# A selective-scan sequence block with a routed expert layer

A Trainium2 kernel in raw Bass, and a series of changes to it. Each change is traced through the code, then its result is given.

The kernel runs a selective-scan block over 4 sequences of 1024 tokens and passes the tokens through a routed expert layer. Each engine has its own program; only semaphores order them, and Sync first adds the credits listed in `CREDITS`. After setup Pool, Scalar, Vector and PE walk `batches`, with 32 slots per batch, 16 units for each of two halves. In a slot PE replicates rows into `bank_d` and `bank_u`, the Scalar engine takes the exponential in `bank_d`, Vector multiplies into `dbu` and scans into `hst`, Pool and Vector multiply by `crep` into the eight-slot `ch_` ring, and PE sums groups of four units in `bank_y`. The 39 expert tiles are spread over the slots of the first three batches, the last of them ending in the first slots of the fourth, and in the last batch Pool gathers their rows into `gat`, which shares `wst`, and Vector combines them into `acc`.

## The inputs

The reference program's inputs, by name, type and shape:

~~~text
L0_attn_x: float32 [4, 1024, 128]
L0_attn_in_proj_w: float32 [256, 128]
L0_attn_in_proj_b: float32 [256]
L0_attn_conv_w: float32 [128, 1, 4]
L0_attn_conv_b: float32 [128]
L0_attn_x_proj_w: float32 [96, 128]
L0_attn_x_proj_b: float32 [96]
L0_attn_dt_proj_w: float32 [128, 64]
L0_attn_dt_proj_b: float32 [128]
L0_attn_A_log: float32 [1, 16]
L0_attn_D_param: float32 [128]
L0_attn_out_proj_w: float32 [128, 128]
L0_attn_out_proj_b: float32 [128]
L0_attn_skip_proj_w: float32 [128, 128]
L0_attn_skip_proj_b: float32 [128]
L0_ffn_rms_w: float32 [128]
L0_ffn_gate_w: float32 [8, 128]
L0_ffn_W1: float32 [8, 128, 512]
L0_ffn_b1: float32 [8, 512]
L0_ffn_W2: float32 [8, 512, 128]
L0_ffn_b2: float32 [8, 128]
~~~

## The kernel

This version passes the check below. Parts that the changes do not touch are left out, as marked.

~~~python
from contextlib import ExitStack
import concourse.bass as bass
from concourse import mybir
F32 = mybir.dt.float32
BF16 = mybir.dt.bfloat16
I32 = mybir.dt.int32
ALU = mybir.AluOpType
ACT = mybir.ActivationFunctionType
AX_X = mybir.AxisListType.X
P = 128
B, T, D = 4, 1024, 128
N = 16
K = 4
R = 64
E, F = 8, 512
L = 512
HALVES = T // L
CH = B * HALVES
BPC = L // P
NB = CH * BPC
EC = P // N
UNITS = D // EC
UB = UNITS * HALVES
QUADS = 4
FC = F // P
TILES = NB + E - 1
TPB = TILES // (B - 1)
assert TPB * (B - 1) == TILES
LN_EPS, RMS_EPS = 1e-5, 1e-6
SOFTPLUS_CUT = 30.0
ROOT_MAGIC = float(0x5F3759DF)
RING_B, RING_P = 4, 8
GAT = 4 * F // P
AHEAD = 2
HEAD = 4
assert HEAD <= UNITS
DVE_P = {15, 31}
DVE_P_LAST = {15, 31, 14, 30, 5, 7, 9, 11, 13, 17, 19, 21, 23, 25, 27, 29}
assert all(w >= HEAD for w in DVE_P | DVE_P_LAST)
SLOT_HIDDEN = (4, 6, 8, 10, 12, 14, 17, 20, 22, 24, 26, 29, 32)
SLOT_DOWN = (7, 9, 11, 13, 15, 19, 21, 23, 25, 27, 30, 33, 35)
SLOT_TURN = (HEAD,) + SLOT_HIDDEN[:-1]
SLOT_GATE = SLOT_HIDDEN[1:] + (34,)
assert len(SLOT_HIDDEN) == len(SLOT_DOWN) == TPB and max(SLOT_DOWN) < UB + HEAD
def tiles_at(slots, b, w, first_one, last):
    if w < HEAD:
        return [] if first_one else [(b - 1, i) for i in range(TPB) if slots[i] == w + UB]
    return [] if last else [(b, i) for i in range(TPB) if slots[i] == w]
SLOT_HI, SLOT_REST, SLOT_MID, SLOT_LO, SLOT_STORE, SLOT_STACK = 0, 1, 3, 4, 6, 8
SLOT_B, SLOT_C = (4, 5), (5, 9)
SLOTS_SUM = (6, 10, 14)
SLOT_SUM_LAST, SLOT_PROJECT = 0, 2
def batches(engine, slot):
    for w in range(HEAD):
        slot(0, w, True, False)
    with engine.Fori(0, B - 1) as b:
        for w in range(HEAD, UB):
            slot(b, w, False, False)
        for w in range(HEAD):
            slot(b + 1, w, False, False)
    for w in range(HEAD, UB):
        slot(B - 1, w, False, True)
FIRST_GATHER, EXTRA_GATHER, GATHER_LAG = 6, 17, 3
def gathers(w):
    def until(v):
        return min(NB, sum(1 + (x in DVE_P_LAST and x >= EXTRA_GATHER) for x in range(FIRST_GATHER, v)))
    return list(range(until(w), until(w + 1)))
def combines(w):
    def until(v):
        return min(NB, sum(len(gathers(x)) for x in range(0, v - GATHER_LAG)))
    return list(range(until(w), until(w + 1)))
def before(units, w):
    return sum(1 for x in units if x < w)
def block_program(nc, x, w_in, w_x, w_dt, w_out, w_skip, w_gate, w_exp, b1b2, cols, out_b2,
                  ident_in, strict_in, sel_in, blocksel_in, red_in, first_in, tile_in, out):
    pool_units = [w for w in range(UB) if w not in DVE_P]
    pool_last = [w for w in range(UB) if w not in DVE_P_LAST]
    NP, ND = len(pool_units), len(DVE_P)
    with ExitStack() as ctx:
        def sb(name, shape, dt=F32):
            return ctx.enter_context(nc.sbuf_tensor(name, shape, dt))
        def sem(name):
            return ctx.enter_context(nc.semaphore(name))
        acc = sb("acc", [P, NB, D])
        dd = sb("dd", [P, CH, 2, L])
        xc = sb("xc", [P, CH, L])
        sres = sb("sres", [P, CH, L])
        hst = sb("hst", [P, UNITS, L])
        xr = hst[:, UNITS // 2:UNITS, :].rearrange("p u (j d) -> p (u j) d", d=D)
        dbu = sb("dbu", [P, RING_B, L])
        ch_ = sb("ch", [P, RING_P, L])
        brep = sb("brep", [P, HALVES, L])
        crep = sb("crep", [P, HALVES, L])
        parts = sb("parts", [P, 3, 2 * L], BF16)
        rest = sb("rest", [P, 2 * L])
        stack = sb("stack", [P, HALVES, 4, 2, L], BF16)
        y1 = sb("y1", [P, L])
        yg = sb("yg", [P, L])
        wst = sb("wst", [P, 2, 2 * F])
        b1st = sb("b1st", [3 * FC, 2, P], BF16)
        b2st = sb("b2st", [3, 2, D], BF16)
        blocksel = sb("blocksel", [3 * FC, F], BF16)
        xs = sb("xs", [P, 2, D])
        xsT = sb("xsT", [P, P])
        th = sb("th", [P, F])
        hid = sb("hid", [P, 2, F])
        ysb = sb("ysb", [P, 2, D])
        xin = [dbu[:, 0:2, :].rearrange("p a l -> p (a l)")[:, 0:L + K - 1],
               dbu[:, 2:4, :].rearrange("p a l -> p (a l)")[:, 0:L + K - 1]]
        xn = xr
        conv = [ch_[:, i, :] for i in range(2)]
        low = [ch_[0:R, 2 + i, :] for i in range(2)]
        gat = wst[:, :, :].rearrange("p s (j d) -> p (s j) d", d=D)
        ident = sb("ident", [P, P])
        strict = sb("strict", [P, P])
        ones = sb("ones", [P, P])
        sel = sb("sel", [P, P], BF16)
        red = sb("red", [P, 4, 32])
        win = sb("win", [P, 2 * D])
        wx = sb("wx", [P, R + 2 * P])
        wdt = sb("wdt", [R, D])
        wout = sb("wout", [P, D])
        wsg = sb("wsg", [P, D + E])
        col = sb("col", [P, 10 + K])
        lowb, rms, cw = col[0:R, 8:9], col[:, 9:10], col[:, 10:10 + K]
        ob = sb("ob", [2, D])
        bias_rep = sb("bias_rep", [P, D])
        nega = sb("nega", [P, 2])
        onesb = sb("onesb", [3, P], BF16)
        bb = wst[0:E, :, :].rearrange("p s f -> p (s f)")[:, 0:3 * (F + D)].rearrange("p (k f) -> p k f", k=3)
        bbp = crep[0:E, :, :].bitcast(BF16).rearrange("p h t -> p (h t)")[:, 0:3 * (F + D)].rearrange("p (k f) -> p k f", k=3)
        stats = sb("stats", [P, NB, 6])
        mv = sb("mv", [P, NB, 2])
        sm = sb("sm", [P, 12, NB])
        rt = hst[:, 2:5, :].rearrange("p u l -> p (u l)").rearrange("p (k e j) -> p k e j", k=6, e=E)
        first = sb("first", [P, E, NB])
        cnt = sb("cnt", [P, 6, E])
        cnti = sb("cnti", [P, E], I32)
# ... lines 139 to 146 left out
        bank = [ctx.enter_context(nc.psum_tensor(f"bank{i}", [P, 512], F32)) for i in range(8)]
        bank_d, bank_u, bank_y, bank_h, bank_m, bank_f = bank[0:2], bank[2:4], bank[4], bank[5], bank[6], bank[7]
        rows_in = nc.dram_tensor("rows_in", [TILES * P, D], F32, kind="Internal").ap()
        rows_out = nc.dram_tensor("rows_out", [TILES * P, D], F32, kind="Internal").ap()
        bias_parts = nc.dram_tensor("bias_parts", [E, 3, F + D], BF16, kind="Internal").ap()
        part_rows = nc.dram_tensor("part_rows", [D, 3, 2, L], BF16, kind="Internal").ap()
# ... lines 153 to 164 left out
        parts_stored = sem("parts_stored")
        stack_in = sem("stack_in")
        out_stored = sem("out_stored")
        const_made = sem("const_made")
# ... lines 169 to 211 left out
        repu = sem("repu")
        exped = sem("exped")
        mulb = sem("mulb")
        scanned = sem("scanned")
        pool_p = sem("pool_p")
        dve_p = sem("dve_p")
        reduced = sem("reduced")
        y1_made = sem("y1_made")
        yg_made = sem("yg_made")
# ... lines 221 to 229 left out
        crep_ready = sem("crep_ready")
        xs_turned = sem("xs_turned")
        xs_copied = sem("xs_copied")
        hidden = sem("hidden")
        tanh_made = sem("tanh_made")
        gated = sem("gated")
        down = sem("down")
        ys_copied = sem("ys_copied")
        combined = sem("combined")
        GATE_CONSTS = [(ident, ident_in), (wsg[:, D:], w_gate), (col, cols)]
        PROJ_CONSTS = [(win, w_in), (wsg[:, 0:D], w_skip), (ob, out_b2)]
        CONSTS = [(bb[:, 0, :], b1b2), (wx, w_x), (wdt, w_dt), (wout, w_out), (strict, strict_in), (rest[:, 0:P], sel_in),
                  (rest[0:3 * FC, P:P + F], blocksel_in),
                  (red, red_in), (first, first_in), (tilec, tile_in)]
        x_blocks = x.rearrange("b (n p) d -> p (b n) d", p=P)
        out_blocks = out.rearrange("b (n p) d -> p (b n) d", p=P)
        BANKS, GROUPS, SLOTS = 2, 2, 2
        CREDITS = [(scanned, BANKS), (mulb, BANKS), (reduced, GROUPS), (down, SLOTS), (hidden, SLOTS), (xs_turned, SLOTS),
                   (gated, 1), (acc_added, 2),
                   (y1_made, 1), (ys_copied, 1), (pool_p, NP), (dve_p, ND), (ys_stored[0], 16), (ys_stored[1], 16)]
        def dd_of(c):
            if isinstance(c, int):
                return dd[:, c, :, :].rearrange("p w t -> p (w t)")
            return dd[:, bass.ds(c, 1), :, :].rearrange("p a w t -> p (a w t)")
        def row_of(tile, c):
            if isinstance(c, int):
                return tile[:, c, :]
            return tile[:, bass.ds(c, 1), :].rearrange("p a t -> p (a t)")
        def skip_banks(c):
            return (4, 7) if c % 2 else (2, 3)
        def blocks_of(c):
            if isinstance(c, int):
                return acc[:, BPC * c:BPC * c + BPC, :]
            return acc[:, bass.ds(c * BPC, BPC), :]
        block = ctx.enter_context(nc.Block())
        @block.sync
        def _(sp):
            for credited, n in CREDITS:
                sp.sem_inc(credited, n)
            for c in range(CH):
# ... lines 270 to 286 left out
            def store_parts(c):
                sp.wait_ge(lo_made, c + 1)
                if not (isinstance(c, int) and c == 0):
                    sp.wait_ge(repd, UNITS * (c - 1) + 1)
                    sp.wait_ge(repu, UNITS * (c - 1) + 1)
                sp.dma_start(part_rows.rearrange("d k w t -> d (k w t)"),
                             parts[:, :, :].rearrange("p k t -> p (k t)")).then_inc(parts_stored, 16)
            def load_stack(c, h):
                sp.wait_ge(parts_stored, 16 * (c + 1))
                for q in range(QUADS):
                    rows = part_rows[32 * q:32 * q + 32].rearrange("(m e) k w t -> (e k) m (w t)", m=4)
                    sp.dma_start(stack[32 * q:32 * q + 3 * EC, h, :, :, :].rearrange("p m w t -> p m (w t)"),
                                 rows).then_inc(stack_in, 16)
            store_parts(0)
            load_stack(0, 0)
# ... lines 302 to 305 left out
            def load_rows(b, i):
                t, s = b * TPB + i, i % 2
                sp.wait_ge(xs_turned, t + (1 if i else 2))
                sp.dma_start(xs[:, s, :], rows_in[bass.ds(t * P, P), :]).then_inc(tile_x_in[s], 16)
            def of_expert(b, i):
                e = sp.value_load(tei[0:1, bass.ds(b * TPB + i, 1)], min_val=0, max_val=E - 1)
                weights[i] = w_exp[bass.ds(e, 1)].rearrange("a p f -> p (a f)")
                biases[i] = bias_parts[bass.ds(e, 1)].rearrange("a k f -> k (a f)")
            def load_w1(b, i):
                t, s = b * TPB + i, i % 2
                of_expert(b, i)
                sp.wait_ge(hidden, t + (1 if i else 2))
                sp.dma_start(wst[:, s, 0:F], weights[i][:, 0:F]).then_inc(tile_w1_in[s], 16)
                sp.dma_start(b1st[:, s, :], biases[i][:, 0:F].rearrange("k (f p) -> k f p", p=P)).then_inc(tile_w1_in[s], 16)
            def load_w2(b, i):
                t, s = b * TPB + i, i % 2
                if i == 0:
                    of_expert(b, i)
                sp.wait_ge(down, t + (1 if i else 2))
                sp.dma_start(wst[:, s, F:], weights[i][:, F:]).then_inc(tile_w2_in[s], 16)
                sp.dma_start(b2st[:, s, :], biases[i][:, F:]).then_inc(tile_w2_in[s], 16)
            def store_rows(b, i):
                t, s = b * TPB + i, i % 2
                sp.wait_ge(ys_copied, t + 1 + 1)
                sp.dma_start(rows_out[bass.ds(t * P, P), :], ysb[:, s, :]).then_inc(ys_stored[s], 16)
            def store_late_rows(b):
                for i in range(TPB):
                    if SLOT_DOWN[i] + 1 >= UB:
                        store_rows(b, i)
            def start(b):
                load_rows(b, 0)
                load_w1(b, 0)
                load_rows(b, 1)
            def batch(b, last):
                for w in range(UB):
                    h, u = divmod(w, UNITS)
                    if not last:
                        for i in range(TPB):
                            if w == SLOT_HIDDEN[i] - 3 and i:
                                load_w1(b, i)
                                if i + 1 < TPB:
                                    load_rows(b, i + 1)
                            if w == min(SLOT_DOWN[i] - 3, UB - 1):
                                load_w2(b, i)
                            if w == SLOT_DOWN[i] + 1:
# ... lines 351 to 371 left out
        def _(pool):
# ... lines 373 to 380 left out
            def bias(n, ins):
                ins.then_inc(bsplit, 1)
                pool.wait_ge(bsplit, n)
# ... lines 384 to 402 left out
            def split_rest(c):
                pool.wait_ge(hi_made, c + 1)
                pool.tensor_tensor(rest[:, :], dd_of(c), parts[:, 0, :], ALU.subtract).then_inc(rest_made, 1)
            def split_lo(c):
                pool.wait_ge(mid_made, c + 1)
                pool.tensor_tensor(parts[:, 2, :], rest[:, :], parts[:, 1, :], ALU.subtract).then_inc(lo_made, 1)
            def slot(b, w, first_one, last):
                h, u = divmod(w, UNITS)
                c = b * HALVES + h
                more = not (last and h == HALVES - 1)
                if u == SLOT_REST and more:
                    split_rest(c + 1)
                if u == SLOT_LO and more:
                    split_lo(c + 1)
                if w in (pool_last if last else pool_units):
                    pool.wait_ge(scanned, b * UB + w + 1 + BANKS)
                    pool.wait_ge(crep_ready, c + 1)
                    pool.wait_ge(reduced, 4 * c + u // 4 - 1 + GROUPS)
                    pool.tensor_tensor(ch_[:, u % RING_P, :], hst[:, u, :], crep[:, h, :], ALU.mult).then_inc(pool_p, 1)
                if last:
                    if w == FIRST_GATHER:
                        for s in range(2):
                            pool.wait_ge(ys_stored[s], 16 * (((TPB + 1 - s) // 2) * (B - 1) + 1))
                    for j in gathers(w):
                        if j >= GAT:
                            pool.wait_ge(combined, j - GAT + 1)
                        pool.indirect_dma_start(out=gat[:, j % GAT, :], out_offset=None, in_=rows_out[:, :],
                                                in_offset=bass.IndirectOffsetOnAxis(ap=posi[:, j:j + 1], axis=0)
                                                ).then_inc(gathered[j % GAT], 16)
            batches(pool, slot)
        @block.scalar
        def _(act):
            def turned(c):
                act.wait_ge(xt_turned, c + 1)
                act.activation(dd[:, c, 1, :], bank[c % 2][:, :], ACT.Copy).then_inc(xt_copied, 1)
            def tap(c):
                act.wait_ge(inx_made, c + 1)
                if c >= 2:
                    act.wait_ge(conv_step, 3 * (c - 1))
                    act.wait_ge(pad_made, 1 + c // 2)
                act.activation(xin[c % 2][:, K - 1:], bank[5][:, :], ACT.Identity, bias=col[:, 0:1]).then_inc(xin_copied, 1)
                act.wait_ge(xin_copied, c + 1)
                if c >= 2:
                    act.wait_ge(xc_made, c - 1)
                act.activation(conv[c % 2], xin[c % 2][:, K - 1:], ACT.Identity, bias=col[:, 2:3],
                               scale=cw[:, K - 1:K]).then_inc(tap_made, 1)
            def gate(c):
                act.wait_ge(inres_made, c + 1)
                act.activation(sres[:, c, :], bank[6][:, :], ACT.Silu, bias=col[:, 1:2]).then_inc(sres_made, 1)
            def halves(c):
                tap(c)
                gate(c)
            def convolved(c):
                act.wait_ge(conv_step, 3 * (c + 1))
                act.activation(xc[:, c, :], conv[c % 2], ACT.Silu).then_inc(xc_made, 1)
            def before_softplus(c):
                act.wait_ge(dt_made, c + 1)
                act.activation(dd[:, c, 1, :], bank[c % 2][:, :], ACT.Identity, bias=col[:, 3:4]).then_inc(x_made, 1)
            def exponential(c):
                act.wait_ge(z_made, c + 1)
                act.activation(dd[:, c, 0, :], dd[:, c, 0, :], ACT.Exp).then_inc(e_made, 1)
            def logarithm(c):
                act.wait_ge(e_made, c + 1)
                act.activation(dd[:, c, 0, :], dd[:, c, 0, :], ACT.Ln, bias=1.0).then_inc(l_made, 1)
            def split_hi(c):
                act.wait_ge(du_made, (1 if c == 0 else CH) if isinstance(c, int) else CH)
                if not (isinstance(c, int) and c == 0):
                    act.wait_ge(parts_stored, 16 * c)
                act.activation(parts[:, 0, :], dd_of(c), ACT.Copy).then_inc(hi_made, 1)
            def split_mid(c):
                act.wait_ge(rest_made, c + 1)
                act.activation(parts[:, 1, :], rest[:, :], ACT.Copy).then_inc(mid_made, 1)
            def brep_copy(c, h):
                act.wait_ge(brep_mm, c + 1)
                if not (isinstance(c, int) and c == 0):
                    act.wait_ge(mulb, UNITS * (c - 1) + 1 + BANKS)
                act.activation(brep[:, h, :], bank_f[:, :], ACT.Identity, bias=col[:, 6:7]).then_inc(brep_ready, 1)
            def crep_copy(c, h):
                act.wait_ge(crep_mm, c + 1)
                if not (isinstance(c, int) and c == 0):
                    act.wait_ge(reduced, 4 * (c - 1) + GROUPS)
                act.activation(crep[:, h, :], bank_f[:, :], ACT.Identity, bias=col[:, 7:8]).then_inc(crep_ready, 1)
            turned(0)
# ... lines 486 to 495 left out
            act.wait_ge(route, 3)
            act.activation(rt[:, 1], rt[:, 0], ACT.Exp).then_inc(rexp_made, 1)
            act.activation(nega[:, 0:1], col[:, 5:6], ACT.Exp).then_inc(expa_made, 1)
            act.wait_ge(consts_in, 16 * len(CONSTS))
            act.activation(sel[:, :], rest[:, 0:P], ACT.Copy).then_inc(sel_made, 1)
# ... lines 501 to 522 left out
                before_softplus(c)
                exponential(c - 2)
            exponential(CH - 2)
            exponential(CH - 1)
            for c in range(1, CH):
                logarithm(c)
            brep_copy(0, 0)
            act.wait_ge(bias_stored, 16)
            crep_copy(0, 0)
            act.wait_ge(nega_made, 1)
            def decay(b, w):
                act.wait_ge(repd, b * UB + w + 1)
                act.activation(bank_d[w % 2][:, :], bank_d[w % 2][:, :], ACT.Exp, scale=nega[:, 1:2]).then_inc(exped, 1)
            decay(0, 0)
            decay(0, 1)
            def gain(b, i):
                act.wait_ge(xs_turned, b * TPB + i + 1 + SLOTS)
                act.activation(xsT[:, :], bank_m[:, 0:P], ACT.Copy, scale=rms).then_inc(xs_copied, 1)
            def half_tanh(b, i):
                t = b * TPB + i
                act.wait_ge(hidden, t + 1 + SLOTS)
                act.wait_ge(gated, t + 1)
                act.activation(th[:, :], bank_h[:, :], ACT.Tanh, scale=0.5).then_inc(tanh_made, 1)
            def copy_rows(b, i):
                t, s = b * TPB + i, i % 2
                act.wait_ge(down, t + 1 + SLOTS)
                act.wait_ge(ys_stored[s], 16 * (b * ((TPB + 1 - s) // 2) + i // 2 + 1))
                act.activation(ysb[:, s, :], bank_m[:, P:2 * P], ACT.Copy).then_inc(ys_copied, 1)
            def slot(b, w, first_one, last):
                h, u = divmod(w, UNITS)
                c = b * HALVES + h
                more = not (last and h == HALVES - 1)
                hn = (h + 1) % 2
                if w + AHEAD < UB:
                    decay(b, w + AHEAD)
                elif not last:
                    decay(b + 1, w + AHEAD - UB)
                turns = tiles_at(SLOT_TURN, b, w, first_one, last)
                for tile in turns[:1] if w == HEAD else []:
                    gain(*tile)
                for tile in tiles_at(SLOT_HIDDEN, b, w, first_one, last):
                    half_tanh(*tile)
                for tile in turns[1:] if w == HEAD else turns:
                    gain(*tile)
                for tile in tiles_at(SLOT_DOWN, b, w, first_one, last):
                    copy_rows(*tile)
                if more and u == SLOT_HI:
                    split_hi(c + 1)
                if more and u == SLOT_MID:
                    split_mid(c + 1)
                if more and u == SLOT_B[h]:
                    brep_copy(c + 1, hn)
                if more and u == SLOT_C[h]:
                    crep_copy(c + 1, hn)
            batches(act, slot)
        @block.vector
        def _(dve):
            steps = [0]
            def stat(ins):
                steps[0] += 1
                ins.then_inc(small, 1)
                dve.wait_ge(small, steps[0])
            dve.memset(xin[0][:, 0:K - 1], 0.0).then_inc(pad_made, 1)
            def inverse_root(value, result, tmp):
                stat(dve.tensor_scalar(result.bitcast(I32), value.bitcast(I32), 1, None, ALU.logical_shift_right))
                stat(dve.tensor_scalar(result.bitcast(I32), result.bitcast(I32), -1.0, ROOT_MAGIC, ALU.mult, ALU.add))
                for _ in range(3):
                    stat(dve.tensor_tensor(tmp, result, result, ALU.mult))
                    stat(dve.scalar_tensor_tensor(out=tmp, in0=tmp, scalar=-0.5, in1=value, op0=ALU.mult, op1=ALU.mult))
                    stat(dve.scalar_tensor_tensor(out=result, in0=tmp, scalar=1.5, in1=result, op0=ALU.add, op1=ALU.mult))
            def statistics(lo, hi):
                blocks = slice(BPC * lo, BPC * hi)
                for j in range(BPC * lo, BPC * hi):
                    if j % BPC == 0:
                        dve.wait_ge(x_in[j // BPC], 16)
                    dve.bn_stats(stats[:, j, :], acc[:, j, :]).then_inc(stat_made, 1)
                dve.wait_ge(stat_made, BPC * hi)
                for j in range(BPC * lo, BPC * hi):
                    dve.bn_aggr(mv[:, j, :], stats[:, j, :]).then_inc(aggregated, 1)
                dve.wait_ge(aggregated, BPC * hi)
                stat(dve.tensor_scalar(sm[:, 0, blocks], mv[:, blocks, 1], LN_EPS, None, ALU.add))
                inverse_root(sm[:, 0, blocks], sm[:, 4, blocks], sm[:, 3, blocks])
            def normalise(c):
                for j in range(BPC):
                    n = BPC * c + j
                    dve.tensor_scalar(xn[:, n, :], acc[:, n, :], mv[:, n, 0:1], sm[:, 4, n:n + 1],
                                      ALU.subtract, ALU.mult).then_inc(xn_made, 1)
            def convolve(c):
                if c % 2:
                    dve.wait_ge(xin_copied, c)
                    dve.tensor_copy(xin[1][:, 0:K - 1], xin[0][:, L:L + K - 1]).then_inc(pad_made, 1)
                    dve.wait_ge(pad_made, 2 + c // 2)
                dve.wait_ge(tap_made, c + 1)
                for n, k in enumerate(range(K - 2, -1, -1)):
                    if n:
                        dve.wait_ge(conv_step, 3 * c + n)
                    dve.scalar_tensor_tensor(out=conv[c % 2], in0=xin[c % 2][:, k:k + L], scalar=cw[:, k:k + 1],
                                             in1=conv[c % 2], op0=ALU.mult, op1=ALU.add).then_inc(conv_step, 1)
            def add_skip_projection(c):
# ... lines 622 to 628 left out
            def low_copy(c):
                dve.wait_ge(low_made, c + 1)
                if c >= 2:
                    dve.wait_ge(dt_made, c - 1)
                dve.tensor_scalar(low[c % 2], bank[2 + c % 2][0:R, :], lowb, None, ALU.add).then_inc(low_copied, 1)
            def cut(c):
                dve.wait_ge(x_made, c + 1)
                dve.tensor_scalar(dd[:, c, 0, :], dd[:, c, 1, :], SOFTPLUS_CUT, None, ALU.min).then_inc(z_made, 1)
            def delta(c):
                dve.wait_ge(l_made, c + 1)
                dve.tensor_tensor(dd[:, c, 0, :], dd[:, c, 0, :], dd[:, c, 1, :], ALU.max).then_inc(delta_made, 1)
            def delta_u(c):
                dve.wait_ge(delta_made, c + 1)
                dve.tensor_tensor(dd[:, c, 1, :], dd[:, c, 0, :], xc[:, c, :], ALU.mult).then_inc(du_made, 1)
            statistics(0, 1)
            normalise(0)
            statistics(1, 2)
            normalise(1)
            dve.wait_ge(gate_in, 16 * len(GATE_CONSTS))
            dve.tensor_scalar(wsg[:, D:], wsg[:, D:], rms, None, ALU.mult).then_inc(gatew_made, 1)
            statistics(2, CH)
            for c in range(2, CH):
                normalise(c)
                if c >= 3:
                    add_skip_projection(c - 3)
            stat(dve.tensor_tensor(sm[:, 8, :], mv[:, :, 1], sm[:, 4, :], ALU.mult))
            stat(dve.tensor_tensor(sm[:, 8, :], sm[:, 8, :], sm[:, 4, :], ALU.mult))
            stat(dve.tensor_scalar(sm[:, 5, :], sm[:, 8, :], RMS_EPS, None, ALU.add))
            inverse_root(sm[:, 5, :], sm[:, 9, :], sm[:, 3, :])
# ... lines 658 to 664 left out
            def step(ins):
                done[0] += 1
                ins.then_inc(route, 1)
                dve.wait_ge(route, done[0])
            def per_token(v):
                return v.unsqueeze(1).broadcast_to([P, E, NB])
            def by_token(v):
                return v.rearrange("p e j -> p j e")
# ... lines 673 to 698 left out
            dve.wait_ge(expa_made, 1)
            dve.tensor_scalar(nega[:, 1:2], nega[:, 0:1], -1.0, None, ALU.mult).then_inc(nega_made, 1)
            dve.wait_ge(rank_made, 1)
            within = bank[7][:, 0:E * NB].rearrange("p (e j) -> p e j", e=E)
# ... lines 703 to 731 left out
            for c in range(1, CH):
                delta(c)
                if c > 1:
                    delta_u(c - 1)
            delta_u(CH - 1)
            def drive(b, w):
                h, u = divmod(w, UNITS)
                dve.wait_ge(repu, b * UB + w + 1)
                dve.wait_ge(brep_ready, b * HALVES + h + 1)
                dve.tensor_tensor(dbu[:, w % RING_B, :], bank_u[w % 2][:, :], brep[:, h, :], ALU.mult).then_inc(mulb, 1)
            def scan(b, w, last):
                h, u = divmod(w, UNITS)
                dve.wait_ge(exped, b * UB + w + 1)
                dve.wait_ge(mulb, b * UB + w + 1 + BANKS)
                v, units_p, units_d = (w - UNITS, pool_last, DVE_P_LAST) if last and w >= UNITS else (w - UNITS, pool_units, DVE_P)
                back = 0 if v >= 0 else 1
                v %= UB
                if v in units_d:
                    dve.wait_ge(dve_p, (b - back) * ND + before(units_d, v) + 1 + ND)
                else:
                    dve.wait_ge(pool_p, (b - back) * NP + before(units_p, v) + 1 + NP)
                if w == UNITS // 2:
                    dve.wait_ge(scattered, 16 * NB)
                start = hst[:, u, L - 1:L] if h else 0.0
                dve.tensor_tensor_scan(hst[:, u, :], bank_d[w % 2][:, :], dbu[:, w % RING_B, :], start,
                                       ALU.mult, ALU.add).then_inc(scanned, 1)
            drive(0, 0)
            drive(0, 1)
            def combine(j):
                dve.wait_ge(gathered[j % GAT], 16 * (j // GAT + 1))
                dve.scalar_tensor_tensor(out=acc[:, j, :], in0=gat[:, j % GAT, :], scalar=score[:, j:j + 1],
                                         in1=acc[:, j, :], op0=ALU.mult, op1=ALU.add).then_inc(combined, 1)
            def add_skip(c):
                dve.wait_ge(reduced, 4 * (c + 1) + GROUPS)
                dve.scalar_tensor_tensor(out=y1[:, :], in0=row_of(xc, c), scalar=col[:, 4:5], in1=bank_y[:, :],
                                         op0=ALU.mult, op1=ALU.add).then_inc(y1_made, 1)
            def gate_sum(c):
                dve.wait_ge(y1_made, c + 1 + 1)
                dve.wait_ge(proj_made, c)
                dve.tensor_tensor(yg[:, :], y1[:, :], row_of(sres, c), ALU.mult).then_inc(yg_made, 1)
            def add_projection(c):
                dve.wait_ge(proj_made, c + 1)
                dve.tensor_tensor(blocks_of(c), blocks_of(c), bank_f[:, :].rearrange("p (j d) -> p j d", d=D),
                                  ALU.add).then_inc(acc_added, 1)
            def slot(b, w, first_one, last):
                h, u = divmod(w, UNITS)
                c = b * HALVES + h
                scan(b, w, last)
                ends = u < HEAD and not (first_one and h == 0)
                if ends and u == 2:
                    gate_sum(c - 1)
                for bt, i in tiles_at(SLOT_GATE, b, w, first_one, last):
                    t = bt * TPB + i
                    dve.wait_ge(tanh_made, t + 1)
                    dve.wait_ge(down, t + (1 if i else 2))
                    dve.scalar_tensor_tensor(out=hid[:, i % 2, :], in0=th[:, :], scalar=1.0, in1=bank_h[:, :],
                                             op0=ALU.add, op1=ALU.mult).then_inc(gated, 1)
                if w + AHEAD < UB:
                    drive(b, w + AHEAD)
                elif not last:
                    drive(b + 1, w + AHEAD - UB)
                if last:
                    for j in combines(w):
                        combine(j)
                if w in (DVE_P_LAST if last else DVE_P):
                    dve.wait_ge(scanned, b * UB + w + 1 + BANKS)
                    dve.wait_ge(crep_ready, c + 1)
                    dve.wait_ge(reduced, 4 * c + u // 4 - 1 + GROUPS)
                    dve.tensor_tensor(ch_[:, u % RING_P, :], hst[:, u, :], crep[:, h, :], ALU.mult).then_inc(dve_p, 1)
                if ends and u == 1:
                    add_skip(c - 1)
                if ends and u == 3:
                    add_projection(c - 1)
            batches(dve, slot)
            for w in range(UB, UB + GATHER_LAG + 1):
                for j in combines(w):
                    combine(j)
# ... lines 809 to 813 left out
        def _(pe):
            def turn(c):
                pe.wait_ge(xn_made, BPC * (c + 1))
                if c >= 2:
                    pe.wait_ge(xt_copied, c - 1)
                for j in range(BPC):
                    mm = pe.transpose(bank[c % 2][:, P * j:P * j + P], xn[:, BPC * c + j, :], ident[:, :])
                mm.then_inc(xt_turned, 1)
# ... lines 822 to 846 left out
            def delta_of_low(c):
                pe.wait_ge(low_copied, c + 1)
                if c >= 2:
                    pe.wait_ge(x_made, c - 1)
                pe.matmul(bank[c % 2][:, :], wdt[:, :], low[c % 2], start=True, stop=True).then_inc(dt_made, 1)
# ... lines 852 to 858 left out
            def crep_matmul(c, h):
                pe.wait_ge(brep_ready, c + 1)
                if SLOT_B[h] < SLOT_PROJECT <= SLOT_C[h] and not (isinstance(c, int) and c == 0):
                    pe.wait_ge(acc_added, c + 1)
                pe.matmul(bank_f[:, :], wx[:, R + P:R + 2 * P], row_of(xc, c), start=True, stop=True).then_inc(crep_mm, 1)
# ... lines 864 to 866 left out
            pe.wait_ge(const_made, 2)
            pe.matmul(bank[7][:, 0:D], ones[0:2, :], ob[:, :], start=True, stop=True).then_inc(bias_mm, 1)
            halves(0)
            turn(1)
# ... lines 871 to 888 left out
            one_hot = rt[:, 3].rearrange("p e j -> p (e j)")
            pe.matmul(bank[7][:, 0:E * NB], strict[:, :], one_hot, start=True, stop=True)
            pe.matmul(bank[7][:, E * NB:2 * E * NB], ones[:, :], one_hot, start=True, stop=True).then_inc(rank_made, 1)
            halves(5)
# ... lines 893 to 897 left out
            delta_of_low(2)
            low_rank(4)
            for c in range(CH - 3, CH):
                delta_of_low(c - 2)
                low_rank(c)
            delta_of_low(CH - 2)
            delta_of_low(CH - 1)
            brep_matmul(0, 0)
            crep_matmul(0, 0)
            def rep_u(b, w):
                h, u = divmod(w, UNITS)
                m, q = divmod(u, QUADS)
                if u == 0:
                    pe.wait_ge(stack_in, 16 * QUADS * (b * HALVES + h + 1))
                pe.wait_ge(mulb, b * UB + w - 1 + BANKS)
                rows = slice(32 * q, 32 * q + 3 * EC)
                pe.matmul(bank_u[w % 2][:, :], sel[rows, :], stack[rows, h, m, 1, :], start=True, stop=True,
                          tile_position=(32 * q, 0)).then_inc(repu, 1)
            def rep_d(b, w):
                h, u = divmod(w, UNITS)
                m, q = divmod(u, QUADS)
                pe.wait_ge(scanned, b * UB + w - 1 + BANKS)
                rows = slice(32 * q, 32 * q + 3 * EC)
                pe.matmul(bank_d[w % 2][:, :], sel[rows, :], stack[rows, h, m, 0, :], start=True, stop=True,
                          tile_position=(32 * q, 0)).then_inc(repd, 1)
            pe.wait_ge(low_copied, CH)
            pe.wait_ge(x_made, CH)
            pe.wait_ge(sel_made, 2)
            for w in range(AHEAD):
                rep_u(0, w)
                rep_d(0, w)
            rep_u(0, AHEAD)
            def reduce(b, h, m, last):
                c = b * HALVES + h
                end = h * UNITS + 4 * m + 4
                units_p, units_d = (pool_last, DVE_P_LAST) if last else (pool_units, DVE_P)
                pe.wait_ge(pool_p, b * NP + before(units_p, end) + NP)
                pe.wait_ge(dve_p, b * ND + before(units_d, end) + ND)
                if m == 0:
                    pe.wait_ge(y1_made, c + 1)
                for q in range(QUADS):
                    mm = pe.matmul(bank_y[32 * q:32 * q + 32, :], red[:, m, :], ch_[:, (4 * m + q) % RING_P, :],
                                   start=(m == 0), stop=(m == 3), tile_position=(0, 32 * q))
                mm.then_inc(reduced, 1)
            def project(c, with_b, with_c):
                pe.wait_ge(yg_made, c + 1)
# ... lines 944 to 948 left out
            def turn_rows(b, i):
                t, s = b * TPB + i, i % 2
                pe.wait_ge(tile_x_in[s], 16 * (b * ((TPB + 1 - s) // 2) + i // 2 + 1))
                pe.wait_ge(ys_copied, t + 1 - min(i, 2))
                pe.transpose(bank_m[:, 0:P], xs[:, s, :], ident[:, :]).then_inc(xs_turned, 1)
            def make_hidden(b, i):
                t, s = b * TPB + i, i % 2
                pe.wait_ge(tile_w1_in[s], 32 * (b * ((TPB + 1 - s) // 2) + i // 2 + 1))
                pe.wait_ge(xs_copied, t + 1)
                pe.wait_ge(gated, t + 1)
                pe.matmul(bank_h[:, :], b1st[:, s, :], blocksel[:, :], start=True, stop=False)
                for f in range(FC):
                    mm = pe.matmul(bank_h[:, P * f:P * f + P], wst[:, s, P * f:P * f + P], xsT[:, :],
                                   start=False, stop=(f == FC - 1))
                mm.then_inc(hidden, 1)
            def make_down(b, i):
                t, s = b * TPB + i, i % 2
                pe.wait_ge(tile_w2_in[s], 32 * (b * ((TPB + 1 - s) // 2) + i // 2 + 1))
                pe.wait_ge(ys_copied, t + 1)
                pe.wait_ge(xs_copied, t + 1 + min(2, TPB - 1 - i))
                pe.wait_ge(gated, t + 1 + 1)
                pe.matmul(bank_m[:, P:2 * P], onesb[:, :], b2st[:, s, :], start=True, stop=False)
                for f in range(FC):
                    mm = pe.matmul(bank_m[:, P:2 * P], hid[:, s, P * f:P * f + P],
                                   wst[:, s, F + D * f:F + D * f + D], start=False, stop=(f == FC - 1))
                mm.then_inc(down, 1)
            def slot(b, w, first_one, last):
                h, u = divmod(w, UNITS)
                c = b * HALVES + h
                more = not (last and h == HALVES - 1)
                ends = u < HEAD and not (first_one and h == 0)
                for ahead, rep in ((AHEAD, rep_d), (AHEAD + 1, rep_u)):
                    if w + ahead < UB:
                        rep(b, w + ahead)
                    elif not last:
                        rep(b + 1, w + ahead - UB)
                if u in SLOTS_SUM:
                    reduce(b, h, SLOTS_SUM.index(u), last)
                if ends and u == SLOT_SUM_LAST:
                    if h:
                        reduce(b, h - 1, 3, last)
                    else:
                        reduce(b - 1, HALVES - 1, 3, last)
                if more and u == SLOT_B[h]:
                    brep_matmul(c + 1, h)
                if more and u == SLOT_C[h]:
                    crep_matmul(c + 1, h)
                if ends and u == SLOT_PROJECT:
                    project(c - 1, c + 1 + (more and SLOT_B[h] < SLOT_PROJECT), c + 1 + (more and SLOT_C[h] < SLOT_PROJECT))
                turns = tiles_at(SLOT_TURN, b, w, first_one, last)
                for tile in turns[:1] if w == HEAD else []:
                    turn_rows(*tile)
                for tile in tiles_at(SLOT_HIDDEN, b, w, first_one, last):
                    make_hidden(*tile)
                for tile in tiles_at(SLOT_DOWN, b, w, first_one, last):
                    make_down(*tile)
                for tile in turns[1:] if w == HEAD else turns:
                    turn_rows(*tile)
            batches(pe, slot)
            reduce(B - 1, HALVES - 1, 3, True)
            project(CH - 1, CH, CH)
def kernel(**inputs):
# ... lines 1011 to 1024 left out
    sel = np.zeros((P, P), np.float32)
    for q in range(QUADS):
        for e in range(EC):
            for k in range(3):
# ... lines 1029 to 1032 left out
    arrays = {
# ... lines 1034 to 1038 left out
        "out_b2": np.stack([at("out_proj_b"), at("skip_proj_b")]),
        "ident": np.eye(P, dtype=np.float32), "strict": np.triu(np.ones((P, P), np.float32), 1), "sel": sel,
        "blocksel": np.tile(np.repeat(np.eye(FC, dtype=np.float32), P, axis=1), (3, 1)), "red": red,
        "first": np.ascontiguousarray(np.broadcast_to((E - np.arange(E, dtype=np.float32))[None, :, None], (P, E, NB))),
# ... lines 1043 to 1046 left out
    args = [nc.dram_tensor(k, v.shape, mybir.dt.from_np(v.dtype), kind="ExternalInput").ap() for k, v in arrays.items()]
    args.append(nc.dram_tensor("out_0_dram", (B, T, D), F32, kind="ExternalOutput").ap())
# ... lines 1049 to 1052 left out
~~~

## The check

Each version is built for the chip and then run in the instruction-level simulator with its race detector on. The run must end, and the outputs must be finite and agree with the reference within bounds. A version can fail by a data race (a PSUM bank conflict among them), a semaphore race, a deadlock, NaN or inf, wrong values, a read of memory that it has not written, or a refusal by the build. The simulator fills memory that was never written with NaN and refuses most reads of bytes that still belong to an earlier tile.

## Change 1, to the kernel above

~~~diff
--- before.py
+++ after.py
@@ -29,7 +29,7 @@
 LN_EPS, RMS_EPS = 1e-5, 1e-6
 SOFTPLUS_CUT = 30.0
 ROOT_MAGIC = float(0x5F3759DF)
-RING_B, RING_P = 4, 8
+RING_A, RING_B, RING_P = 2, 4, 8
 GAT = 4 * F // P
 AHEAD = 2
 HEAD = 4
@@ -48,7 +48,7 @@
     return [] if last else [(b, i) for i in range(TPB) if slots[i] == w]
 SLOT_HI, SLOT_REST, SLOT_MID, SLOT_LO, SLOT_STORE, SLOT_STACK = 0, 1, 3, 4, 6, 8
 SLOT_B, SLOT_C = (4, 5), (5, 9)
-SLOTS_SUM = (6, 10, 14)
+SLOTS_SUM = (6, 11, 13)
 SLOT_SUM_LAST, SLOT_PROJECT = 0, 2
 def batches(engine, slot):
     for w in range(HEAD):
@@ -60,7 +60,7 @@
             slot(b + 1, w, False, False)
     for w in range(HEAD, UB):
         slot(B - 1, w, False, True)
-FIRST_GATHER, EXTRA_GATHER, GATHER_LAG = 6, 17, 3
+FIRST_GATHER, EXTRA_GATHER, GATHER_LAG = 5, 17, 5
 def gathers(w):
     def until(v):
         return min(NB, sum(1 + (x in DVE_P_LAST and x >= EXTRA_GATHER) for x in range(FIRST_GATHER, v)))
@@ -87,6 +87,7 @@
         sres = sb("sres", [P, CH, L])
         hst = sb("hst", [P, UNITS, L])
         xr = hst[:, UNITS // 2:UNITS, :].rearrange("p u (j d) -> p (u j) d", d=D)
+        da = sb("da", [P, RING_A, L])
         dbu = sb("dbu", [P, RING_B, L])
         ch_ = sb("ch", [P, RING_P, L])
         brep = sb("brep", [P, HALVES, L])
@@ -112,7 +113,7 @@
         low = [ch_[0:R, 2 + i, :] for i in range(2)]
         gat = wst[:, :, :].rearrange("p s (j d) -> p (s j) d", d=D)
         ident = sb("ident", [P, P])
-        strict = sb("strict", [P, P])
+        strict = ysb[:, 0, :]
         ones = sb("ones", [P, P])
         sel = sb("sel", [P, P], BF16)
         red = sb("red", [P, 4, 32])
@@ -123,7 +124,7 @@
         wsg = sb("wsg", [P, D + E])
         col = sb("col", [P, 10 + K])
         lowb, rms, cw = col[0:R, 8:9], col[:, 9:10], col[:, 10:10 + K]
-        ob = sb("ob", [2, D])
+        ob = ysb[0:2, 1, :]
         bias_rep = sb("bias_rep", [P, D])
         nega = sb("nega", [P, 2])
         onesb = sb("onesb", [3, P], BF16)
@@ -244,7 +245,7 @@
         x_blocks = x.rearrange("b (n p) d -> p (b n) d", p=P)
         out_blocks = out.rearrange("b (n p) d -> p (b n) d", p=P)
         BANKS, GROUPS, SLOTS = 2, 2, 2
-        CREDITS = [(scanned, BANKS), (mulb, BANKS), (reduced, GROUPS), (down, SLOTS), (hidden, SLOTS), (xs_turned, SLOTS),
+        CREDITS = [(scanned, BANKS), (exped, BANKS), (mulb, BANKS), (reduced, GROUPS), (down, SLOTS), (hidden, SLOTS), (xs_turned, SLOTS),
                    (gated, 1), (acc_added, 2),
                    (y1_made, 1), (ys_copied, 1), (pool_p, NP), (dve_p, ND), (ys_stored[0], 16), (ys_stored[1], 16)]
         def dd_of(c):
@@ -532,7 +533,8 @@
             act.wait_ge(nega_made, 1)
             def decay(b, w):
                 act.wait_ge(repd, b * UB + w + 1)
-                act.activation(bank_d[w % 2][:, :], bank_d[w % 2][:, :], ACT.Exp, scale=nega[:, 1:2]).then_inc(exped, 1)
+                act.wait_ge(scanned, b * UB + w - RING_A + 1 + BANKS)
+                act.activation(da[:, w % RING_A, :], bank_d[w % 2][:, :], ACT.Exp, scale=nega[:, 1:2]).then_inc(exped, 1)
             decay(0, 0)
             decay(0, 1)
             def gain(b, i):
@@ -640,9 +642,8 @@
             def delta_u(c):
                 dve.wait_ge(delta_made, c + 1)
                 dve.tensor_tensor(dd[:, c, 1, :], dd[:, c, 0, :], xc[:, c, :], ALU.mult).then_inc(du_made, 1)
-            statistics(0, 1)
+            statistics(0, 2)
             normalise(0)
-            statistics(1, 2)
             normalise(1)
             dve.wait_ge(gate_in, 16 * len(GATE_CONSTS))
             dve.tensor_scalar(wsg[:, D:], wsg[:, D:], rms, None, ALU.mult).then_inc(gatew_made, 1)
@@ -741,7 +742,7 @@
                 dve.tensor_tensor(dbu[:, w % RING_B, :], bank_u[w % 2][:, :], brep[:, h, :], ALU.mult).then_inc(mulb, 1)
             def scan(b, w, last):
                 h, u = divmod(w, UNITS)
-                dve.wait_ge(exped, b * UB + w + 1)
+                dve.wait_ge(exped, b * UB + w + 1 + BANKS)
                 dve.wait_ge(mulb, b * UB + w + 1 + BANKS)
                 v, units_p, units_d = (w - UNITS, pool_last, DVE_P_LAST) if last and w >= UNITS else (w - UNITS, pool_units, DVE_P)
                 back = 0 if v >= 0 else 1
@@ -753,7 +754,7 @@
                 if w == UNITS // 2:
                     dve.wait_ge(scattered, 16 * NB)
                 start = hst[:, u, L - 1:L] if h else 0.0
-                dve.tensor_tensor_scan(hst[:, u, :], bank_d[w % 2][:, :], dbu[:, w % RING_B, :], start,
+                dve.tensor_tensor_scan(hst[:, u, :], da[:, w % RING_A, :], dbu[:, w % RING_B, :], start,
                                        ALU.mult, ALU.add).then_inc(scanned, 1)
             drive(0, 0)
             drive(0, 1)
@@ -907,8 +908,6 @@
             def rep_u(b, w):
                 h, u = divmod(w, UNITS)
                 m, q = divmod(u, QUADS)
-                if u == 0:
-                    pe.wait_ge(stack_in, 16 * QUADS * (b * HALVES + h + 1))
                 pe.wait_ge(mulb, b * UB + w - 1 + BANKS)
                 rows = slice(32 * q, 32 * q + 3 * EC)
                 pe.matmul(bank_u[w % 2][:, :], sel[rows, :], stack[rows, h, m, 1, :], start=True, stop=True,
@@ -916,17 +915,18 @@
             def rep_d(b, w):
                 h, u = divmod(w, UNITS)
                 m, q = divmod(u, QUADS)
-                pe.wait_ge(scanned, b * UB + w - 1 + BANKS)
+                if u == 0:
+                    pe.wait_ge(stack_in, 16 * QUADS * (b * HALVES + h + 1))
+                pe.wait_ge(exped, b * UB + w - 1 + BANKS)
                 rows = slice(32 * q, 32 * q + 3 * EC)
                 pe.matmul(bank_d[w % 2][:, :], sel[rows, :], stack[rows, h, m, 0, :], start=True, stop=True,
                           tile_position=(32 * q, 0)).then_inc(repd, 1)
             pe.wait_ge(low_copied, CH)
             pe.wait_ge(x_made, CH)
             pe.wait_ge(sel_made, 2)
-            for w in range(AHEAD):
+            for w in range(AHEAD + 1):
+                rep_d(0, w)
                 rep_u(0, w)
-                rep_d(0, w)
-            rep_u(0, AHEAD)
             def reduce(b, h, m, last):
                 c = b * HALVES + h
                 end = h * UNITS + 4 * m + 4
@@ -977,11 +977,11 @@
                 c = b * HALVES + h
                 more = not (last and h == HALVES - 1)
                 ends = u < HEAD and not (first_one and h == 0)
-                for ahead, rep in ((AHEAD, rep_d), (AHEAD + 1, rep_u)):
-                    if w + ahead < UB:
-                        rep(b, w + ahead)
+                for rep in (rep_d, rep_u):
+                    if w + AHEAD + 1 < UB:
+                        rep(b, w + AHEAD + 1)
                     elif not last:
-                        rep(b + 1, w + ahead - UB)
+                        rep(b + 1, w + AHEAD + 1 - UB)
                 if u in SLOTS_SUM:
                     reduce(b, h, SLOTS_SUM.index(u), last)
                 if ends and u == SLOT_SUM_LAST:
~~~

The change has decay write to a new two-slot da ring that the scan reads, re-gates rep_d on a credited exped, puts strict and ob inside ysb, and shifts SLOTS_SUM, the gather constants and statistics. Two things are to be checked: whether every rewrite of bank_d and da waits for the last reader of that slot, and whether strict and ob are read before copy_rows first writes ysb.

`rep_d` fills `bank_d[w % 2]`, and `decay` is now the only reader of that fill. `exped` starts at 2, and in batch 0 `pe.wait_ge(exped, b * UB + w - 1 + BANKS)` asks for w + 1: the credit plus decays 0 to w - 2. Two fills pass on credit; each later one follows the read of its bank. For `da`, `decay` asks `scanned` for w + 1, credit 2 plus scans 0 to w - 2, and `scan` asks `exped` for w + 3, which includes its own decay. The `stack_in` wait sits in `rep_d`, which now precedes `rep_u` of the same unit.

`strict` is read by the rank matmul and `ob` by the one that increments `bias_mm`, both issued before `batches(pe, slot)`. `copy_rows` first writes `ysb` when `down` reaches 3, credit 2 plus `make_down(0, 0)`. The Trainium skill (TensorE: Matmul & The Clock Gate) has matmuls complete in program order, so both reads are over.

The sums at 6, 11 and 13 follow units 3, 7 and 11. Before gather 0, now in slot 5, Pool still waits on `ys_stored` for all 39 stores. Gather 31, in slot 29, needs 16 combines; combine 15 runs in slot 24.

Verdict: it passes the check.

Result: the version passed the check.

## Change 2, on top of change 1

~~~diff
--- before.py
+++ after.py
@@ -48,7 +48,7 @@
     return [] if last else [(b, i) for i in range(TPB) if slots[i] == w]
 SLOT_HI, SLOT_REST, SLOT_MID, SLOT_LO, SLOT_STORE, SLOT_STACK = 0, 1, 3, 4, 6, 8
 SLOT_B, SLOT_C = (4, 5), (5, 9)
-SLOTS_SUM = (6, 11, 13)
+SLOTS_SUM = (6, 11, 14)
 SLOT_SUM_LAST, SLOT_PROJECT = 0, 2
 def batches(engine, slot):
     for w in range(HEAD):
@@ -60,7 +60,7 @@
             slot(b + 1, w, False, False)
     for w in range(HEAD, UB):
         slot(B - 1, w, False, True)
-FIRST_GATHER, EXTRA_GATHER, GATHER_LAG = 5, 17, 5
+FIRST_GATHER, EXTRA_GATHER, GATHER_LAG = 6, 17, 3
 def gathers(w):
     def until(v):
         return min(NB, sum(1 + (x in DVE_P_LAST and x >= EXTRA_GATHER) for x in range(FIRST_GATHER, v)))
@@ -106,8 +106,7 @@
         th = sb("th", [P, F])
         hid = sb("hid", [P, 2, F])
         ysb = sb("ysb", [P, 2, D])
-        xin = [dbu[:, 0:2, :].rearrange("p a l -> p (a l)")[:, 0:L + K - 1],
-               dbu[:, 2:4, :].rearrange("p a l -> p (a l)")[:, 0:L + K - 1]]
+        xin = [hst[:, u:u + 2, :].rearrange("p a l -> p (a l)")[:, 0:L + K - 1] for u in (0, 5)]
         xn = xr
         conv = [ch_[:, i, :] for i in range(2)]
         low = [ch_[0:R, 2 + i, :] for i in range(2)]
@@ -245,7 +244,7 @@
         x_blocks = x.rearrange("b (n p) d -> p (b n) d", p=P)
         out_blocks = out.rearrange("b (n p) d -> p (b n) d", p=P)
         BANKS, GROUPS, SLOTS = 2, 2, 2
-        CREDITS = [(scanned, BANKS), (exped, BANKS), (mulb, BANKS), (reduced, GROUPS), (down, SLOTS), (hidden, SLOTS), (xs_turned, SLOTS),
+        CREDITS = [(scanned, BANKS), (mulb, BANKS), (reduced, GROUPS), (down, SLOTS), (hidden, SLOTS), (xs_turned, SLOTS),
                    (gated, 1), (acc_added, 2),
                    (y1_made, 1), (ys_copied, 1), (pool_p, NP), (dve_p, ND), (ys_stored[0], 16), (ys_stored[1], 16)]
         def dd_of(c):
~~~

The change moves the two xin buffers from dbu into hst, returns the gather constants to 6, 17, 3, sets the third reduce slot to 14 and drops the exped entry from CREDITS. Two things are to be checked: whether exped can reach the values that rep_d and scan wait for, and whether hst units 0, 1, 5 and 6 hold nothing else live while xin is in use.

`exped` now has no entry in `CREDITS`, so it starts at 0, and only `decay` increments it. The setup loop issues `rep_d(0, 0)` first, and `pe.wait_ge(exped, b * UB + w - 1 + BANKS)` asks for 0 + 0 - 1 + 2 = 1. The first increment belongs to `decay(0, 0)`, which waits for `repd` to reach 1, and `repd` is incremented only by `rep_d`. Each waits for the other.

The stop spreads. `rep_u(0, 0)` stands behind `rep_d(0, 0)` on PE, so `repu` stays 0 and Vector stops at `drive(0, 0)`. No scan runs, `scanned` keeps its credit of 2, and Pool's first product asks for 3. `scan` has a fault of its own: the final one asks `exped` for 96 + 31 + 1 + 2 = 130, while 4 batches of 32 slots give 128 decays. `rep_d` is met first because it needs the very first count.

In `hst`, `xin` takes units 0, 1, 5 and 6, `rt` takes 2 to 4 and `xr` 8 to 15. They share no byte, so the second place is clear, but the engines never leave the circle at `exped`.

Verdict: it deadlocks.

Result: the version deadlocked.

~~~text
DeadlockException: Deadlock detected!
simulate(): machine quiescent with 33 timeline(s) still parked — deadlock:
  core 0 I-1469: parked on SemWait { wait: SyncWait { sync_type: semaphore, id: 188, ant_name: Some("scanned"), wait_mode: sem_ge_imm, wait_value: Some(3), wait_reg: None }, receive_overhead_ns: 8 }
  core 0 I-2065: parked on SemWait { wait: SyncWait { sync_type: semaphore, id: 184, ant_name: Some("repd"), wait_mode: sem_ge_imm, wait_value: Some(1), wait_reg: None }, receive_overhead_ns: 4 }
  core 0 I-3045: parked on SemWait { wait: SyncWait { sync_type: semaphore, id: 185, ant_name: Some("repu"), wait_mode: sem_ge_imm, wait_value: Some(1), wait_reg: None }, receive_overhead_ns: 11 }
[cut]
~~~

## Change 3, on top of change 1

~~~diff
--- before.py
+++ after.py
@@ -106,8 +106,7 @@
         th = sb("th", [P, F])
         hid = sb("hid", [P, 2, F])
         ysb = sb("ysb", [P, 2, D])
-        xin = [dbu[:, 0:2, :].rearrange("p a l -> p (a l)")[:, 0:L + K - 1],
-               dbu[:, 2:4, :].rearrange("p a l -> p (a l)")[:, 0:L + K - 1]]
+        xin = [hst[:, u:u + 2, :].rearrange("p a l -> p (a l)")[:, 0:L + K - 1] for u in (0, 5)]
         xn = xr
         conv = [ch_[:, i, :] for i in range(2)]
         low = [ch_[0:R, 2 + i, :] for i in range(2)]
~~~

The change moves the two xin buffers out of dbu and into units 0 to 1 and 5 to 6 of hst. Two things are to be checked: whether those units stay clear of rt and xr while xin is live, and whether the first scans write them only after the last tap and convolve have read xin.

`hst` has 16 units of 512 floats. One `xin` buffer takes `L + K - 1`, 515 floats, so `xin[0]` lies in units 0 and 1 and `xin[1]` in units 5 and 6. `rt` is `hst[:, 2:5, :]`, units 2 to 4, and `xr` starts at `UNITS // 2`, units 8 to 15. These ranges share no byte, so the zero pad that `memset` puts in unit 0 also survives.

`convolve(7)` waits for `tap_made` 8, so once `conv_step` is 24 both kinds of reader have finished. In the version it starts from, the two buffers are `dbu` slots 0 to 3, overwritten by `drive(0, 0)` to `drive(0, 3)` behind `pe.wait_ge(low_copied, CH)` and `pe.wait_ge(x_made, CH)`; that version passed with the race detector on, so `xin` is already dead at those drives. The new overwriters are later still: in batch 0 `scan` asks `mulb` for w + 3, credit 2 plus drives 0 to w. Units 0 and 1 are written after drives 0 and 1 respectively, units 5 and 6 after drives 2 and 3. In half 0 `start` is 0.0, so no scan reads what `xin` left behind.

Verdict: it passes the check.

Result: the version passed the check.

## Change 4, to the kernel above

~~~diff
--- before.py
+++ after.py
@@ -29,7 +29,7 @@
 LN_EPS, RMS_EPS = 1e-5, 1e-6
 SOFTPLUS_CUT = 30.0
 ROOT_MAGIC = float(0x5F3759DF)
-RING_B, RING_P = 4, 8
+RING_A, RING_B, RING_P = 2, 4, 8
 GAT = 4 * F // P
 AHEAD = 2
 HEAD = 4
@@ -48,7 +48,7 @@
     return [] if last else [(b, i) for i in range(TPB) if slots[i] == w]
 SLOT_HI, SLOT_REST, SLOT_MID, SLOT_LO, SLOT_STORE, SLOT_STACK = 0, 1, 3, 4, 6, 8
 SLOT_B, SLOT_C = (4, 5), (5, 9)
-SLOTS_SUM = (6, 10, 14)
+SLOTS_SUM = (6, 11, 14)
 SLOT_SUM_LAST, SLOT_PROJECT = 0, 2
 def batches(engine, slot):
     for w in range(HEAD):
@@ -60,7 +60,7 @@
             slot(b + 1, w, False, False)
     for w in range(HEAD, UB):
         slot(B - 1, w, False, True)
-FIRST_GATHER, EXTRA_GATHER, GATHER_LAG = 6, 17, 3
+FIRST_GATHER, EXTRA_GATHER, GATHER_LAG = 5, 17, 5
 def gathers(w):
     def until(v):
         return min(NB, sum(1 + (x in DVE_P_LAST and x >= EXTRA_GATHER) for x in range(FIRST_GATHER, v)))
@@ -640,9 +640,8 @@
             def delta_u(c):
                 dve.wait_ge(delta_made, c + 1)
                 dve.tensor_tensor(dd[:, c, 1, :], dd[:, c, 0, :], xc[:, c, :], ALU.mult).then_inc(du_made, 1)
-            statistics(0, 1)
+            statistics(0, 2)
             normalise(0)
-            statistics(1, 2)
             normalise(1)
             dve.wait_ge(gate_in, 16 * len(GATE_CONSTS))
             dve.tensor_scalar(wsg[:, D:], wsg[:, D:], rms, None, ALU.mult).then_inc(gatew_made, 1)
~~~

The change defines an unused RING_A, moves the second reduce to slot 11, starts gathers at slot 5 with a lag of 5, and merges the first two statistics calls. Two things are to be checked: whether the wait on ys_stored at slot 5 ensures that wst is no longer read and rows_out is complete, and whether the waits on reduced for ch_ reuse can all be met.

In slot 5 of the last batch Pool waits for `ys_stored` at 16 * 22 and 16 * 19. Less the credits of 16, that is 21 and 18 stores, all 39 tiles, and the Trainium skill (DMA: Bandwidth & Descriptors) states that the full 16 means the data has landed, so `rows_out` is complete. Each store follows `ys_copied`, hence `down`, hence that tile's last read of `wst`. The last tile has its `make_down` in slot 3, which needs no Pool product from slot 5 on. Later gathers wait on `combined`: number 16 in slot 19 needs combine 0 of slot 10, and number 31 in slot 29 needs combine 15 of slot 24.

With the credit of 2, a product of unit u needs 4c + u//4 - 1 sums. Units 8 to 11 need the sum of slot 6, units 12 to 15 that of slot 11, and units 0 to 3 of the next half that of slot 14. Before the sum in slot 11 PE needs scans 0 to 11, drive 12 and products 4 to 7. The products that a scan waits for lie at least 16 units back, so every wait is met.

Verdict: it passes the check.

Result: the version passed the check.

## Change 5, to the kernel above

~~~diff
--- before.py
+++ after.py
@@ -48,7 +48,7 @@
     return [] if last else [(b, i) for i in range(TPB) if slots[i] == w]
 SLOT_HI, SLOT_REST, SLOT_MID, SLOT_LO, SLOT_STORE, SLOT_STACK = 0, 1, 3, 4, 6, 8
 SLOT_B, SLOT_C = (4, 5), (5, 9)
-SLOTS_SUM = (6, 10, 14)
+SLOTS_SUM = (6, 11, 14)
 SLOT_SUM_LAST, SLOT_PROJECT = 0, 2
 def batches(engine, slot):
     for w in range(HEAD):
~~~

The change moves the second reduce of each half from slot 10 to slot 11 and leaves its waits and operands as they are. Two things are to be checked: whether the Pool and Vector products that wait on reduced before reusing ch_ slots can always proceed, and whether reduce still reads units 4 to 7 before those ch_ slots are overwritten.

A product waits for `reduced` at `4 * c + u // 4 - 1 + GROUPS`; with the credit of 2 that is 4c + u//4 - 1 finished sums. Units 8 to 11 need sum 0 of their half, issued in slot 6. Units 12 to 15 need sum 1, now in slot 11. Ahead of sum 1 in half 0, PE issues `rep_d` for unit 13, which needs scans 0 to 11, and `rep_u` for unit 14, which needs drive 12. Vector issues drive 12 in slot 10 and scan 11 in slot 11; its products up to unit 11 need no sum later than sum 0, and scans wait for products 16 units back. Sum 1 itself needs products 4 to 7. Nothing it awaits is waiting for it.

Sum 1 reads `ch_[:, (4 * m + q) % RING_P, :]`, slots 4 to 7. Their next writers are units 12 to 15, which need 4c + 2 sums. `mm.then_inc(reduced, 1)` hangs on the last of the four matmuls, and the Trainium skill (TensorE: Matmul & The Clock Gate) has matmuls complete in program order, so all four reads are over before any slot is overwritten.

Verdict: it passes the check.

Result: the version passed the check.

## Change 6, on top of change 4

~~~diff
--- before.py
+++ after.py
@@ -29,7 +29,7 @@
 LN_EPS, RMS_EPS = 1e-5, 1e-6
 SOFTPLUS_CUT = 30.0
 ROOT_MAGIC = float(0x5F3759DF)
-RING_A, RING_B, RING_P = 2, 4, 8
+RING_B, RING_P = 4, 8
 GAT = 4 * F // P
 AHEAD = 2
 HEAD = 4
@@ -915,7 +915,9 @@
             def rep_d(b, w):
                 h, u = divmod(w, UNITS)
                 m, q = divmod(u, QUADS)
-                pe.wait_ge(scanned, b * UB + w - 1 + BANKS)
+                if u == 0:
+                    pe.wait_ge(stack_in, 16 * QUADS * (b * HALVES + h + 1))
+                pe.wait_ge(exped, b * UB + w - 1 + BANKS)
                 rows = slice(32 * q, 32 * q + 3 * EC)
                 pe.matmul(bank_d[w % 2][:, :], sel[rows, :], stack[rows, h, m, 0, :], start=True, stop=True,
                           tile_position=(32 * q, 0)).then_inc(repd, 1)
~~~

The change removes the unused RING_A and makes rep_d wait on stack_in at each half's first unit and on exped in place of scanned. Two things are to be checked: whether exped can reach the value that the first rep_d waits for, and whether scan has finished reading a bank_d bank before rep_d overwrites it.

`exped` has no entry in `CREDITS`: it starts at 0, and only `decay` increments it. In setup `rep_u(0, 0)` goes first and passes on the `mulb` credit. `rep_d(0, 0)` then asks `exped` for 0 + 0 - 1 + 2 = 1. The count would come from `decay(0, 0)`, which waits for `repd` to reach 1, and `repd` comes only from `rep_d`. PE and the Scalar engine hold each other. `rep_u(0, 1)` is behind `rep_d(0, 0)`, so `repu` stays at 1 and Vector stops at `drive(0, 1)`, which asks for 2. No scan runs; `scanned` stays at 2 while Pool's first product asks for 3.

`decay` works in place, and `scan` still reads `bank_d[w % 2]` after it. An `exped` count says only that the exponential is done. The `rep_u` ahead of `rep_d` for unit w waits for drive w - 2, which Vector issues before scan w - 2. No line puts that scan before the overwrite, so this is a second fault. It is not met first, because no `rep_d` ever starts and the circle closes at unit 0.

Verdict: it deadlocks.

Result: the version deadlocked.

~~~text
DeadlockException: Deadlock detected!
simulate(): machine quiescent with 32 timeline(s) still parked — deadlock:
  core 0 I-1469: parked on SemWait { wait: SyncWait { sync_type: semaphore, id: 188, ant_name: Some("scanned"), wait_mode: sem_ge_imm, wait_value: Some(3), wait_reg: None }, receive_overhead_ns: 8 }
  core 0 I-2065: parked on SemWait { wait: SyncWait { sync_type: semaphore, id: 184, ant_name: Some("repd"), wait_mode: sem_ge_imm, wait_value: Some(1), wait_reg: None }, receive_overhead_ns: 8 }
  core 0 I-2067: parked on DeviceAcquire { device: Engine { engine: Activation, component: WAIT_STAGE }, role: OTHER, parts: DeviceParts { mask: 65535, mode: 0 } }
  core 0 I-2069: parked on DeviceAcquire { device: Engine { engine: Activation, component: WAIT_STAGE }, role: OTHER, parts: DeviceParts { mask: 65535, mode: 0 } }
[cut]
~~~
